# A change to a kernel

A Trainium2 kernel in raw Bass. Each change is traced through the code before it is run; then its result is given, and at the end why.

## The inputs

From the reference program:

~~~python
kernel_name = 'mk_conv_attn_hybrid_d2_conv_nchw512_r4_dbc99f'
~~~

The reference program's inputs, by name, type and shape:

~~~text
x: float32 [16, 128, 28, 28]
L0_conv_dw_w: float32 [128, 1, 3, 3]
L0_conv_dw_b: float32 [128]
L0_conv_bn1_g: float32 [128]
L0_conv_bn1_b: float32 [128]
L0_conv_bn1_m: float32 [128]
L0_conv_bn1_v: float32 [128]
L0_conv_pw_w: float32 [128, 128, 1, 1]
L0_conv_pw_b: float32 [128]
L0_conv_bn2_g: float32 [128]
L0_conv_bn2_b: float32 [128]
L0_conv_bn2_m: float32 [128]
L0_conv_bn2_v: float32 [128]
L1_attn_Wq: float32 [128, 128]
L1_attn_Wk: float32 [128, 128]
L1_attn_Wv: float32 [128, 128]
L1_ffn_Wr: float32 [128, 8]
L1_ffn_W1: float32 [8, 128, 512]
L1_ffn_b1: float32 [8, 512]
L1_ffn_W2: float32 [8, 512, 128]
L1_ffn_b2: float32 [8, 128]
~~~

## The kernel

This version passes the check below. Parts that the changes do not touch are left out, as marked.

~~~python
from contextlib import ExitStack
import concourse.bass as bass
from concourse import mybir
F32 = mybir.dt.float32
F16 = mybir.dt.float16
BF16 = mybir.dt.bfloat16
I32 = mybir.dt.int32
U32 = mybir.dt.uint32
ALU = mybir.AluOpType
ACT = mybir.ActivationFunctionType
AX = mybir.AxisListType
P = 128
IMAGES, SIDE = 16, 28
L = SIDE * SIDE
# ... lines 15 to 26 left out
E, HID = 8, 512
# ... lines 28 to 37 left out
BANK = 512
DEEP = 4
EARLY_IMAGES = 13
EARLY = -(-(2 * EARLY_IMAGES * L - E * (TILE - 1)) // TILE)
LATE = TILES - EARLY
HELD = IMAGES - 2
AHEAD = 4
KNOWN = -(-((2 * EARLY_IMAGES * L + E * (TILE - 1)) // TILE + 1) // DEEP) * DEEP
FETCHED, ROW_BUFFERS = 6, 8
SUM_DEEP, SUM_AHEAD = 4, 2
STORE_BATCHES = 4
TAKE = 16
STORE_DEEP = STORE_BATCHES * DEEP
HELD_AT = (0, 12)
LATE_TABLES_AT = 26
LATE_PARTS = 6
PADS_AT = 44
# ... lines 55 to 62 stand in the diff
LOGITS = NT * P
NORMS = 2 * NT + 1
STEPS = IMAGES + 3
OVER_FIRST = (IMAGES * L - 2 * E * HID) // L
assert max(WEIGHTS_AT) < OVER_FIRST + 3 < 10
LOOP_FROM, LOOP_TO = 10, IMAGES - 2
SUM_PARTS = 7
DVE_STEPS = {"x": 4, "norm": 7, "z": 15}
def build(nc, a, out):
    xs16 = nc.dram_tensor("dispatched_rows", (XROWS, ROW), F16, kind="Internal").ap()
    xs = xs16.bitcast(U32)
    ys = nc.dram_tensor("expert_rows", (2 * TOKENS, P), F32, kind="Internal").ap()
    planes = nc.dram_tensor("conv_planes", (2, 2, P, PLANE), F16, kind="Internal").ap()
    x_img = a["x"].rearrange("b c h w -> b c (h w)")
    out_img = out.rearrange("b c h w -> b c (h w)")
    with ExitStack() as ctx:
# ... lines 79 to 82 left out
        psum = [ctx.enter_context(nc.psum_tensor(f"pair_{n}", [P, 2 * BANK], F32)) for n in "abcd"]
        pa, pb, pc, pd = psum
# ... lines 85 to 87 left out
        before = sb("before", [P, P], BF16)
# ... lines 89 to 100 left out
        avg_all = sb("avg_all", [P, P], F32)
# ... lines 102 to 145 left out
        staged = t2_all[:, IMAGES * L - 2 * E * HID:IMAGES * L].rearrange("p (n e h) -> p n e h", n=2, e=E)
# ... lines 147 to 180 left out
        tanh = sb("tanh", [P, 2, DEEP, 2], F32)
        share = sb("share", [P, 2, DEEP, 2], F32)
        dest = sb("dest", [P, STORE_BATCHES, DEEP, 2], I32)
        w1_place = w1[:, :, :].rearrange("p n c -> p (n c)").bitcast(F32)
        w2_place = w2[:, :, :].rearrange("p n c -> p (n c)").bitcast(F32)
        fetched = p1_area[0:TT, :].rearrange("p (u t k d) -> p u t k d", u=FETCHED, t=NT, k=2)
        later = w1_place[0:TT, 0:(ROW_BUFFERS - FETCHED) * 2 * NT * P].rearrange("p (u t k d) -> p u t k d", u=ROW_BUFFERS - FETCHED, t=NT, k=2)
        ysum = w2_place[0:TT, 0:SUM_DEEP * NT * P].rearrange("p (u t d) -> p u t d", u=SUM_DEEP, t=NT)
        o = seen_g[:, 0:2 * SUM_DEEP * L].bitcast(F32).rearrange("p (u l) -> p u l", u=SUM_DEEP)
        S = {n: sem(n) for n in (
            "w_loaded", "dw_loaded", "pool_const", "w_turned", "w_copied", "consts_ready", "bn_var", "bn_root",
            "dve_taps", "taps_ready", "dve_set", "b2_split", "b2_moved",
            "x_loaded_0", "x_loaded_1", "again_0", "again_1", "gstat_ready", "gmean_ready", "gvar_ready", "xn_ready", "xhi_ready", "xlo_ready", "high_out", "plane_out", "stacked_0", "stacked_1", "tile_gate", "plane_gate", "conv_ready",
            "h1_ready", "pwm_ready", "pw_ready", "h2_ready", "x1_ready",
            "stats1_ready", "stats2_ready", "var_ready", "root_ready", "norm_ready",
            "t1_ready", "xn1_ready", "xnt_ready", "xt_ready",
# ... lines 197 to 203 stand in the diff
            "h_ready", "g_ready", "g_hi_ready", "ghl_ready", "arg_ready", "tanh_ready", "gate_ready",
            "dest_ready", "y_ready", "y_copied", "stored_0", "stored_1", "stored_2", "stored_3",
            "yl_loaded_0", "yl_loaded_1", "yl_loaded_2", "yl_loaded_3", "yl_loaded_4", "yl_loaded_5", "yl_loaded_6", "yl_loaded_7", "ysum_ready", "yt_ready", "o_ready", "out_0", "out_1", "out_2", "out_3",
        )}
        def rows_of(i):
            b = i % ROW_BUFFERS
            return fetched[:, b] if b < FETCHED else later[:, b - FETCHED]
        block = ctx.enter_context(nc.Block())
        PAIRS = IMAGES // 2
        def some(value):
            return not (isinstance(value, int) and value <= 0)
        class Step:
            def __init__(self, k, j, u, held=False):
                self.k, self.j, self.u, self.held = k, j, u, held
            def image(self, d):
                if isinstance(self.k, int) and not 0 <= self.k - d < IMAGES:
                    return None
                if isinstance(self.k, int) and self.held != (d == 4 and self.k - d >= HELD):
# ... lines 222 to 228 left out
            for k in range(LOOP_FROM):
                body(Step(k, k // 2, k % 2))
            with eng.Fori(LOOP_FROM // 2, LOOP_TO // 2) as j:
                body(Step(2 * j, j, 0))
                body(Step(2 * j + 1, j, 1))
            for k in range(LOOP_TO, end):
                body(Step(k, k // 2, k % 2))
        def weights_of(step):
            return WEIGHTS_AT.get(step.k, ()) if isinstance(step.k, int) else ()
        def table(engine, entries, t, count, most):
            if isinstance(t, int):
                count = min(count, TILES - t)
            return nc.values_load_multi_w_load_instructions(
                entries[0:1, bass.ds(t, count)], engines=[engine], min_val=0, max_val=most,
                skip_runtime_bounds_check_because="VectorE has bounded every entry of the tables")[1]
        def batch_of(t):
# ... lines 245 to 250 stand in the diff
        def _(sp):
            sp.dma_start(xb[:, 0, :], x_img[0]).then_inc(S["x_loaded_0"], 16)
            with nc.allow_non_contiguous_dma(reason="small parameters"):
                for s in range(PARTS):
                    rows_of_part = slice(s * GROUP_CHANNELS, (s + 1) * GROUP_CHANNELS)
                    sp.dma_start(dw_w[rows_of_part, :, :], a["L0_conv_dw_w"].rearrange("(g p) k h w -> p g (k h w)", p=GROUP_CHANNELS)).then_inc(S["dw_loaded"], 16)
                sp.dma_start(xb[:, 1, :], x_img[1]).then_inc(S["x_loaded_1"], 16)
                for n, name in enumerate(("L1_attn_Wq", "L1_attn_Wk", "L1_attn_Wv")):
                    sp.dma_start(w_raw[:, n, :], a[name]).then_inc(S["w_loaded"], 16)
                sp.dma_start(w_raw[:, 3, :], a["L0_conv_pw_w"].rearrange("o c h w -> o (c h w)")).then_inc(S["w_loaded"], 16)
                sp.dma_start(wr[:, :], a["L1_ffn_Wr"]).then_inc(S["w_loaded"], 16)
                sp.dma_start(b2_raw[:, :], a["L1_ffn_b2"].rearrange("(k e) d -> k (e d)", k=1)).then_inc(S["w_loaded"], 16)
            sp.dma_start(x1[:, 0, :], x_img[0]).then_inc(S["again_0"], 16)
            sp.dma_start(x1[:, 1, :], x_img[1]).then_inc(S["again_1"], 16)
            def stage_weights(n):
                sp.dma_start(staged[:, 0, n, :], a["L1_ffn_W1"][n]).then_inc(S[f"staged_{n // 2}"], 16)
                sp.dma_start(staged[:, 1, n, :].rearrange("p (f d) -> p f d", f=FC),
                             a["L1_ffn_W2"][n].rearrange("(f p) d -> p f d", p=P)).then_inc(S[f"staged_{n // 2}"], 16)
# ... lines 269 to 277 left out
            def stack_high(i, j, u):
                if some(64 * j):
                    gate(f"stacked_{u}", 64 * j)
                if some(i - 1):
                    gate("conv_ready", i - 1)
                gate("xhi_ready", i + 1)
                sp.dma_start(planes[u, 0], plane[:, 0, :]).then_inc(S["high_out"], 16)
            def stack_low(i, u):
                gate("high_out", 16 * i + 16)
                for s in (0, 2):
                    stack_part(s, u)
                gate("xlo_ready", i + 1)
                sp.dma_start(planes[u, 1], plane[:, 1, :]).then_inc(S["plane_out"], 16)
                gate("plane_out", 16 * i + 16)
                for s in (1, 3):
                    stack_part(s, u)
            def stack_part(s, u):
                sp.dma_start(stacked[s * GROUP_CHANNELS:(s + 1) * GROUP_CHANNELS, u, :, :],
# ... lines 296 to 304 stand in the diff
                    i, _, u = step.image(3)
                    sp.wait_ge(S["t2_ready"], i + 1)
                    if isinstance(i, int) and i == OVER_FIRST:
                        sp.wait_ge(S["w_lo_ready"], 2 * E)
                    sp.dma_start(t2_all[:, bass.ds(i * L, L)], t2[:, u, :]).then_inc(S[f"t2_kept_{u}"], 16)
                    if not isinstance(i, int) or i + 2 < IMAGES:
                        sp.dma_start(x1[:, u, :], x_img[bass.ds(i + 2, 1)].rearrange("a c l -> c (a l)")).then_inc(S[f"again_{u}"], 16)
                if step.image(0):
                    i, _, u = step.image(0)
                    stack_low(i, u)
                if step.image(0) and (not isinstance(step.k, int) or step.k + 2 < IMAGES):
# ... lines 316 to 321 stand in the diff
                    if step.k == SPARE_AT:
                        pad_spare_tiles()
            steps(sp, body, STEPS - 1)
            sp.wait_ge(S["b2_split"], 2)
            sp.dma_start(b2[0:1, :], b2_tmp[:, 0, :]).then_inc(S["b2_moved"], 16)
            sp.dma_start(b2[1:2, :], b2_tmp[:, 1, :]).then_inc(S["b2_moved"], 16)
            tiles_at = {}
            def take_rows(t):
                count = min(DEEP, TILES - t)
                tiles_at.update(zip(range(t, t + count), table(mybir.EngineType.SP, tile_row, t, count, XROWS - TILE)))
            def load_tile(t):
                q, half = batch_of(t)
                slot = t % DEEP
                if some(2 * (t - DEEP + 1)):
                    sp.wait_ge(S["h_ready"], 2 * (t - DEEP + 1))
                sp.dma_start_transpose(xrt[:, slot, :, :], xs16[bass.ds(tiles_at[t], TILE), 0:2 * P]).then_inc(S[f"xrt_loaded_{slot}"], 16)
                if slot == 0 and some(q - 1):
# ... lines 339 to 346 left out
            def load_y(i):
                if some(i + 1 - ROW_BUFFERS):
# ... lines 349 to 357 left out
            for t in range(AHEAD, TILES):
                if PADS_AT <= t < PADS_AT + E:
                    place_pad(t - PADS_AT)
                if t == EARLY:
                    sp.wait_ge(S["sent_0"], 16 * 2 * NT * PAIRS)
                    sp.wait_ge(S["sent_1"], 16 * 2 * NT * PAIRS)
# ... lines 364 to 379 left out
        def _(pool):
# ... lines 381 to 404 left out
            const(G.memset(avg_all[:], 1.0 / P))
# ... lines 406 to 431 left out
            def gate(name, value):
                pool.wait_ge(S[name], value)
                pool.sem_inc(S["gates"], 1)
            rows_end = pool.to_reg(XROWS - 1)
            table_end = pool.to_reg(2 * TOKENS - 1)
            def body(step):
                if step.image(0):
                    i, _, u = step.image(0)
                    gate("xhi_ready", i + 1)
                    G.tensor_tensor(padx[:, 1, 1:1 + SIDE, 1:1 + SIDE], xn64[:, :].rearrange("p (h w) -> p h w", w=SIDE),
                                    padx[:, 0, 1:1 + SIDE, 1:1 + SIDE], ALU.subtract).then_inc(S["xlo_ready"], 1)
# ... lines 443 to 448 left out
            def rows_whole(i):
                gate("lo_ready", i + 1)
                gate("rows_ready", i + 1)
# ... lines 452 to 472 left out
        @block.tensor
        def _(pe):
            T = nc.tensor
            pe.wait_ge(S["pool_const"], FIRST_CONSTS)
            def turn_weights():
                pe.wait_ge(S["pool_const"], POOL_CONSTS)
                pe.wait_ge(S["w_loaded"], 16 * W_LOADS)
                for n in range(4):
                    last = T.transpose(pa[:, n * P:(n + 1) * P], w_raw[:, n, :], ident[:])
                last.then_inc(S["w_turned"], 1)
                pe.wait_ge(S["gvar_ready"], 1)
                T.matmul(pc[:, 0:E], avg_all[:], wr[:], start=True, stop=True).then_inc(S["w_turned"], 1)
                pe.wait_ge(S["w_copied"], 2)
            def group_mean(i):
                if some(i - 2):
# ... lines 488 to 503 stand in the diff
            def conv(step, i, j, u, first, end):
                if first == 0:
                    if step.image(3):
                        gate("seen_ready", NT * (i - 2) + 5)
                    gate("taps_ready", 1)
                    gate(f"stacked_{u}", 64 * j + 64)
                for tap in range(first, end):
                    ky, kx = tap // 3, tap % 3
                    for h in range(2):
                        for g in range(PARTS):
                            last = T.matmul(pa[g * GROUP_CHANNELS:(g + 1) * GROUP_CHANNELS, h * BANK:h * BANK + HALF], tap_w[:, g, tap, :],
                                            stacked_rows[:, u, g, ky + 14 * h:ky + 14 * h + 14, kx:kx + SIDE],
                                            start=(tap == 0), stop=(tap == TAPS - 1), tile_position=(0, g * GROUP_CHANNELS))
# ... lines 517 to 523 stand in the diff
                pe.wait_ge(S["pwm_ready"], i + 1)
                pe.wait_ge(S["h1_ready"], i + 1)
                for h in range(2):
# ... lines 527 to 532 stand in the diff
                for t in range(NT):
                    last = T.transpose(pb[0:TT, t * P:(t + 1) * P], x1[:, u, t * TT:(t + 1) * TT], ident[:])
                last.then_inc(S["t1_ready"], 1)
            def turn_xn(i):
                pe.wait_ge(S["xn1_ready"], i + 1)
                for t in range(NT):
                    last = T.transpose(pb[:, t * P:t * P + TT], xn[:, t, :], ident[0:TT, 0:TT])
                last.then_inc(S["xnt_ready"], 1)
            def project(pair, w, ready):
                for c0, c1 in ((0, BANK), (BANK, L)):
                    last = T.matmul(pair[:, c0:c1], w_t[:, w, :], xt[:, c0:c1], start=True, stop=True)
                last.then_inc(S[ready], 1)
            def queries(step, i):
                if step.image(4):
                    pe.wait_ge(S["rank_read"], i - 1)
                pe.wait_ge(S["xt_ready"], i + 1)
                project(pb, 0, "q_ready")
# ... lines 550 to 553 left out
            def values(i):
                if some(i):
                    pe.wait_ge(S["t2_ready"], i)
                pe.wait_ge(S["xt_ready"], i + 1)
                for t in range(NT):
                    last = T.matmul(pc[0:TT, t * P:(t + 1) * P], xt[:, t * TT:(t + 1) * TT], w_t[:, 2, :], start=True, stop=True)
                last.then_inc(S["v_ready"], 1)
            def scores(step, i, ts):
                for t in ts:
# ... lines 563 to 566 left out
                    if t == 1:
                        pe.wait_ge(S["sv_ready"], i + 1)
                        if step.image(0):
                            pe.wait_ge(S["gvar_ready"], i + 4)
                    if 2 <= t < 6:
                        pe.wait_ge(S["seen_ready"], i * NT + t - 1)
                    if t == 6:
                        pe.wait_ge(S["seen_ready"], i * NT + t)
                    for c0 in range(0, width, BANK):
                        c1 = min(c0 + BANK, width)
                        last = T.matmul(score_pair(t)[0:TT, c0:c1], sk[:, t * TT:(t + 1) * TT], sq[:, t * TT + c0:t * TT + c1], start=True, stop=True)
                    last.then_inc(S["score_ready"], 1)
            def attend(i):
                pe.wait_ge(S["tri_ready"], i + 1)
                pe.wait_ge(S["sv_ready"], i + 1)
                for h in range(2):
                    tiles = [t for t in range(NT) if t * TT < (h + 1) * HALF]
                    for t in tiles:
                        l0 = max(t * TT, h * HALF)
# ... lines 586 to 594 stand in the diff
                    T.transpose(pd[0:TT, t * P:(t + 1) * P], t2[:, u, t * TT:(t + 1) * TT], ident[:])
            def logits(u):
                for t in range(NT):
                    last = T.matmul(pd[0:TT, LOGITS + t * E:LOGITS + (t + 1) * E], t2[:, u, t * TT:(t + 1) * TT], wr_c[:], start=True, stop=True)
                last.then_inc(S["t2t_ready"], 1)
            def rank(i, pair):
                pe.wait_ge(S["chosen_ready"], i + 1)
                T.matmul(pair[:, 0:(NT + 1) * E], before[0:TT, :], chosen[:, :], start=True, stop=False)
                for t in range(NT):
                    n_after = NT - t
                    last = T.matmul(pair[:, (t + 1) * E:(NT + 1) * E].rearrange("p (t e) -> p t e", e=E), ones[0:TT, :],
                                    chosen[:, t * E:(t + 1) * E].rearrange("p (k e) -> p k e", k=1).broadcast_to([TT, n_after, E]),
                                    start=False, stop=(t == NT - 1))
# ... lines 608 to 621 stand in the diff
                if add:
                    turn_x1(step, add[0], add[2])
                if att:
                    scores(step, att[0], (2, 3, 4, 5))
                if cnv:
                    conv(step, *cnv, 0, 2)
                if att:
                    scores(step, att[0], (6,))
                if cnv:
# ... lines 631 to 640 stand in the diff
                    rank(moe[0], pb)
                if add:
# ... lines 643 to 648 stand in the diff
            def held_t2(i):
                pe.wait_ge(S["h2_ready"], IMAGES)
                pe.wait_ge(S["rank_read"], i)
                pe.wait_ge(S["xn2_ready"], i)
                pe.wait_ge(S["t2_ready"], i + 1)
                for t in range(NT):
                    T.transpose(pa[0:TT, t * P:(t + 1) * P], t2[:, i % 2, t * TT:(t + 1) * TT], ident[:])
                for t in range(NT):
                    last = T.matmul(pa[0:TT, LOGITS + t * E:LOGITS + (t + 1) * E], t2[:, i % 2, t * TT:(t + 1) * TT], wr_c[:], start=True, stop=True)
                last.then_inc(S["t2t_ready"], 1)
            pe.wait_ge(S["tables_early"], 1)
            pe.wait_ge(S["b2_moved"], 32)
            pe.wait_ge(S["w_lo_ready"], 2 * E)
            pe.wait_ge(S["rank_read"], HELD)
            pe.wait_ge(S["xn2_ready"], HELD)
            def hidden(t):
                w0 = experts[t] * HID
                hp, slot = (pb, pc)[t % 2], t % DEEP
                if some(2 * (t - 1)):
                    pe.wait_ge(S["g_ready"], 2 * (t - 1))
                pe.wait_ge(S[f"xrt_loaded_{slot}"], 16 * (t // DEEP) + 16)
                for f in range(FC):
                    for m, (wp, xp) in enumerate(((0, 0), (0, 1), (1, 0))):
                        last = T.matmul(hp[:, f * TILE:(f + 1) * TILE], w1[:, wp, bass.ds(w0 + f * P, P)],
# ... lines 673 to 675 left out
            def output(t):
                w0, c0 = experts[t] * HID, experts[t] * P
                if some(t - 1):
                    pe.wait_ge(S["y_copied"], t - 1)
                pe.wait_ge(S["ghl_ready"], 2 * t + 2)
                for s in range(2):
                    b0 = (t % 2) * BANK + s * P
                    dst = pd[:, b0:b0 + P]
                    T.matmul(dst, two_rows[:], b2[:, bass.ds(c0, P)], start=True, stop=False)
                    for f in range(FC):
                        for m, (wp, gp) in enumerate(((0, 0), (1, 0), (0, 1))):
                            last = T.matmul(dst, ghl[:, t % 2, gp, f * TILE + s * P:f * TILE + (s + 1) * P],
# ... lines 688 to 698 left out
            for t in range(TILES):
                for i in range(HELD, IMAGES):
                    if t == HELD_AT[i - HELD]:
                        held_t2(i)
                    if t == HELD_AT[i - HELD] + 8:
                        pe.wait_ge(S["xn2_ready"], i + 1)
# ... lines 705 to 710 left out
            def turn_sum(i):
                if some(i + 1 - SUM_DEEP):
                    pe.wait_ge(S["o_ready"], i + 1 - SUM_DEEP)
                pe.wait_ge(S["ysum_ready"], i + 1)
                for t in range(NT):
                    last = T.transpose(psum[i % SUM_DEEP][:, t * P:t * P + TT], ysum[:, i % SUM_DEEP, t, :], ident[0:TT, 0:TT])
# ... lines 717 to 720 left out
        def _(act):
            A = nc.scalar
            with nc.allow_non_contiguous_dma(reason="small parameters"):
                for n, name in enumerate(CHANNEL_PARAMETERS):
# ... lines 725 to 730 left out
            def halves(pair):
                return pair[:, :].rearrange("p (h c) -> p h c", h=2)[:, :, 0:HALF]
            def normalise(i, u):
                if some(i):
                    act.wait_ge(S["xlo_ready"], i)
                A.activation(xn64[:, :], xb[:, u, :], ACT.Identity, scale=gs[:, 22:23], bias=shift[:, GN:GN + 1]).then_inc(S["xn_ready"], 1)
            def high_plane(i):
                if some(16 * i):
                    act.wait_ge(S["plane_out"], 16 * i)
                elif isinstance(i, int):
# ... lines 741 to 744 left out
            def first_relu(i):
                if isinstance(i, int) and i == 0:
                    act.wait_ge(S["consts_ready"], 1)
                if some(i):
# ... lines 749 to 752 left out
            def second_relu(i):
                if some(i):
                    act.wait_ge(S["x1_ready"], i)
                act.wait_ge(S["pw_ready"], i + 1)
                A.activation(h2[:, :].rearrange("p (h c) -> p h c", h=2), halves(pd), ACT.Relu,
                             scale=bn[:, 1, 6:7], bias=bn[:, 1, 7:8]).then_inc(S["h2_ready"], 1)
            def norm_rows(out_, pair, n0, ts, done, width=P):
                for t in ts:
                    last = A.activation(out_[:, t, 0:width], pair[0:TT, t * P:t * P + width], ACT.Identity,
# ... lines 762 to 764 left out
            def copy_xt(i):
                if some(i):
                    act.wait_ge(S["v_ready"], i)
                act.wait_ge(S["xnt_ready"], i + 1)
                A.activation(xt[:, :].rearrange("p (t k) -> p t k", k=TT), pb[:, 0:NT * P].rearrange("p (t k) -> p t k", k=P)[:, :, 0:TT],
                             ACT.Copy).then_inc(S["xt_ready"], 1)
            def see(i, ts):
                for t in ts:
                    if t == 0:
                        if some(i):
                            act.wait_ge(S["att_ready"], i)
                    act.wait_ge(S["score_ready"], i * NT + t + 1)
                    A.activation(seen[:, t * L + t * TT:(t + 1) * L], score_pair(t)[0:TT, 0:L - t * TT], ACT.Sign).then_inc(S["seen_ready"], 1)
            def over_threshold(out_, pair, i, ready, done):
                act.wait_ge(S[ready], i + 1)
                A.activation(out_, pair[:, 0:L], ACT.Relu, bias=below_qk[:, 0:1]).then_inc(S[done], 1)
            def high_rows(i, j, u):
                if some(16 * 2 * NT * j):
# ... lines 783 to 791 stand in the diff
                act.wait_ge(S["var_ready"], step.k + 1)
                A.activation(root[:, :], var[:, :], ACT.Sqrt).then_inc(S["root_ready"], 1)
            def body(step):
                norm, cnv, add, att, moe = (step.image(d) for d in range(5))
                if att:
                    see(att[0], range(6))
                if step.normed():
                    deviations(step)
                if att:
                    see(att[0], (6,))
                if step.normed():
                    act.wait_ge(S["norm_ready"], step.k + 1)
                if add:
                    if some(add[0]):
                        act.wait_ge(S["xnt_ready"], add[0])
                    norm_rows(xn, pb, 0, range(NT), "xn1_ready")
                if norm:
                    normalise(norm[0], norm[2])
                    high_plane(norm[0])
                if isinstance(step.k, int) and step.k == 0:
                    block_deviations()
                if add:
                    copy_xt(add[0])
                if cnv:
                    first_relu(cnv[0])
                if moe:
                    if some(moe[0]):
# ... lines 819 to 826 stand in the diff
                    over_threshold(sk[:, :], pa, add[0], "k_ready", "sk_ready")
                    over_threshold(sq[:, :], pb, add[0], "q_ready", "sq_ready")
            steps(act, body)
            act.wait_ge(S["tables_early"], 1)
            def half_of(tensor, t, h):
                return tensor[:, t % 2, GELU_HALF * h:GELU_HALF * (h + 1), :].rearrange("p f k -> p (f k)")
            def gelu(t):
                hp = (pb, pc)[t % 2]
                if some(2 * (t - 1)):
                    act.wait_ge(S["ghl_ready"], 2 * (t - 1))
                for h in range(2):
                    act.wait_ge(S["h_ready"], 2 * t + h + 1)
                    A.activation(half_of(g, t, h), hp[:, h * BANK:(h + 1) * BANK], ACT.Gelu, scale=1.0 / WSCALE).then_inc(S["g_ready"], 1)
            def high_half(t):
                if some(t - 1):
                    act.wait_ge(S["y_ready"], t - 1)
# ... lines 843 to 853 left out
            for t in range(TILES):
                for i in range(HELD, IMAGES):
# ... lines 856 to 861 left out
                    if at + 4 <= t < at + 8:
                        norm_rows(xf, pa, NT, range(2 * (t - at - 4), min(2 * (t - at - 3), NT)), "xn2_ready", P - 1)
# ... lines 864 to 877 left out
        def _(dve):
# ... lines 879 to 901 left out
            def block_scales():
# ... lines 903 to 907 left out
                link(V.tensor_tensor(bn[:, :, 3], chan[:, 0:2], chan_bn[:, :, 2], ALU.subtract))
# ... lines 909 to 912 left out
                V.tensor_tensor(wr_c[:, :], wr[:, :], pc[:, 0:E], ALU.subtract).then_inc(S["w_copied"], 1)
                V.tensor_scalar(bn[:, 0, 2:3], bn[:, 0, 6:7], 1.0 / (WSCALE * WSCALE), None, ALU.mult).then_inc(S["consts_ready"], 1)
            def make_taps():
# ... lines 916 to 922 left out
                link(V.tensor_tensor(dw64[half:P, :, :], dw64[half:P, :, :], dw16[half:P, :, :], ALU.subtract))
# ... lines 924 to 949 left out
            def group_variance(i):
                dve.wait_ge(S["gmean_ready"], i + 1)
                V.tensor_scalar(gs[:, 14:15], pc[:, 0:1], 0.25, None, ALU.mult)
                V.tensor_scalar(gs[:, 15:16], pc[:, 1:2], 1.0 / L, EPS, ALU.mult, ALU.add)
                V.tensor_scalar(gs[:, 16:17], pc[:, 0:1], -0.25, None, ALU.mult).then_inc(S["gvar_ready"], 1)
                dve.wait_ge(S["gvar_ready"], i + 1)
                V.scalar_tensor_tensor(out=var[:, GN:GN + 1], in0=gs[:, 14:15], scalar=gs[:, 16:17], in1=gs[:, 15:16], op0=ALU.mult, op1=ALU.add)
            def token_stats(pair, n0, done):
                for t in range(NT):
                    last = V.bn_stats(st[:, 6 * (n0 + t):6 * (n0 + t) + 6], pair[0:TT, t * P:(t + 1) * P])
                last.then_inc(S[done], 1)
            def variances(link, step):
# ... lines 962 to 968 left out
                link(V.tensor_tensor(ln[:, 1, :], stats[:, 1], stats[:, 4], ALU.subtract))
# ... lines 970 to 972 left out
            def scales(link, step, pair):
# ... lines 974 to 980 left out
                if step.image(4):
                    last_channel = pair[0:TT, 0:NT * P].rearrange("p (t c) -> p c t", c=P)[:, P - 1, :]
# ... lines 983 to 986 left out
            def mask_weights(i):
                link = Chain("dve_x", DVE_STEPS["x"] * i)
                dve.wait_ge(S["h1_ready"], i + 1)
                if some(i):
# ... lines 991 to 994 left out
            def add_block(i, j, u):
                link = Chain("dve_x", DVE_STEPS["x"] * i + 2)
                dve.wait_ge(S["h2_ready"], i + 1)
# ... lines 998 to 1006 left out
            def hide_later(i):
                if some(NT * i + NT):
# ... lines 1009 to 1011 left out
            def add_attention(i, j, u):
                if some(16 * j):
# ... lines 1014 to 1016 left out
                V.tensor_tensor(t2[:, u, :].rearrange("p (t h q) -> p t h q", t=NT, h=2),
                                pc[:, :].rearrange("p (h c) -> p h c", h=2)[:, :, 0:HALF].rearrange("p h (q t) -> p t h q", t=NT),
# ... lines 1019 to 1027 left out
            def take_logits(i, pair):
                V.tensor_copy(rt[:, 10, :], pair[0:TT, LOGITS:LOGITS + NT * E]).then_inc(S["logit_read"], 1)
            def route(i, j, u, following, att):
# ... lines 1031 to 1040 left out
                if some(16 * 2 * NT * j):
                    dve.wait_ge(S[f"sent_{u}"], 16 * 2 * NT * j)
                fields = rows[:, u, :, 2 * P:ROW].bitcast(F32)
                V.tensor_scalar(fields[:, :, 0], token[:, :], 2.0, None, ALU.mult)
                V.tensor_scalar(fields[:, :, 1], rs[:, 3, :], -1.0, float(E), ALU.mult, ALU.add)
                V.tensor_tensor(fields[:, :, 2], rs[:, 2, :], rs[:, 0, :], ALU.subtract)
                link(V.tensor_scalar(token[:, :], token[:, :], float(L), None, ALU.add))
                return link
            def place(link, i, u, pair):
                dve.wait_ge(S["rank_ready"], i + 1)
                link(V.tensor_tensor(rt3(7), pair[0:TT, 0:NT * E].rearrange("p (t e) -> p t e", e=E), bc_mid(base[0:TT, :], NT), ALU.add))
                V.tensor_tensor(base[:, :], base[:, :], pair[:, NT * E:(NT + 1) * E], ALU.add).then_inc(S["rank_read"], 1)
                dve.wait_ge(S["rank_read"], i + 1)
                V.tensor_tensor(rt3(8), rt3(4), rt3(7), ALU.mult)
                link(V.tensor_tensor(rt3(9), rt3(6), rt3(7), ALU.mult))
                with nc.allow_low_precision(reason="one whole number below 2**24 and zeros in each sum"):
                    V.tensor_reduce(pos[:, u, :, 0], rt3(8), AX.X, ALU.add)
                    V.tensor_reduce(pos[:, u, :, 1], rt3(9), AX.X, ALU.add).then_inc(S["rows_ready"], 1)
                assert link.n == DVE_STEPS["z"], link.n
# ... lines 1060 to 1068 stand in the diff
                    V.scalar_tensor_tensor(out=w[:, 1, bass.ds(j * HID, HID)], in0=staged[:, stage, j, :], scalar=WSCALE,
                                           in1=w[:, 0, bass.ds(j * HID, HID)], op0=ALU.mult, op1=ALU.subtract).then_inc(S["w_lo_ready"], 1)
            def body(step):
# ... lines 1072 to 1079 stand in the diff
                    dve.wait_ge(S["t2t_ready"], moe[0] + 1)
                    token_stats(pd, NT, "stats2_ready")
                if add:
                    dve.wait_ge(S["t1_ready"], add[0] + 1)
                    token_stats(pb, 0, "stats1_ready")
                if step.normed():
                    variances(norm_link, step)
                if moe:
                    take_logits(moe[0], pd)
                if step.normed():
                    scales(norm_link, step, pd)
                if isinstance(step.k, int) and step.k == 0:
                    block_variances()
                    make_taps()
                    block_scales()
                if att:
                    hide_later(att[0])
                if moe:
                    z_link = route(*moe, following, att)
                else:
                    for part in range(SUM_PARTS):
# ... lines 1101 to 1108 stand in the diff
                    place(z_link, moe[0], moe[2], pb)
# ... lines 1110 to 1119 stand in the diff
                    early_tables()
            def counts(link, from_, shift_, compare, into):
                link(V.scalar_tensor_tensor(out=tsmall[:, 0, :], in0=descend[:, :], scalar=float(REGION), in1=from_, op0=ALU.mult, op1=ALU.add))
                link(V.tensor_scalar(tsmall[:, 1, :], tsmall[:, 0, :], -float(E * REGION + shift_), None, ALU.add))
                link(V.tensor_tensor(over, bc_last(tsmall[:, 1, :], MAXT), tcount[:, :, :], compare))
                link(V.tensor_reduce(into, over, AX.X, ALU.add))
            def summed(link, numbers, into, n):
                sums = tbig[:, 0, 0:n * n].rearrange("p (a b) -> p a b", a=n)
                link(V.tensor_tensor(sums, upto[:, 0:n, 0:n], bc_mid(numbers, n), ALU.mult))
                link(V.tensor_reduce(into, sums, AX.X, ALU.add))
            def tile_experts(link, ends, t0, count, runs):
                ended = tbig[:, 0, 0:count * runs].rearrange("p (t e) -> p t e", e=runs)
                link(V.tensor_tensor(ended, bc_last(tile_no[:, 0:count], runs), bc_mid(ends, count), ALU.is_ge))
                V.tensor_reduce(tile_expert[:, t0:t0 + count], ended, AX.X, ALU.add)
            def tile_rows(link, skips, t0, count, first, runs):
# ... lines 1135 to 1142 left out
            def early_tables():
# ... lines 1144 to 1151 left out
                V.tensor_tensor(used[:, 1:E], tsmall[:, 5, 1:E], tsmall[:, 5, 0:E - 1], ALU.subtract)
# ... lines 1153 to 1157 left out
            def late_tables(part):
# ... lines 1159 to 1167 left out
                elif part == 2:
                    V.tensor_tensor(late[:, 2, 0:runs], ends, starts[:, 0:runs], ALU.subtract)
                    link(V.tensor_tensor(late[:, 3, 0:runs], starts[:, 1:runs + 1], ends, ALU.subtract))
# ... lines 1171 to 1183 left out
            def split_b2():
                V.tensor_scalar(b2_tmp[:, 0, :], b2_raw[:, :], WSCALE, None, ALU.mult).then_inc(S["b2_split"], 1)
                dve.wait_ge(S["b2_split"], 1)
                V.scalar_tensor_tensor(out=b2_tmp[:, 1, :], in0=b2_raw[:, :], scalar=WSCALE, in1=b2_tmp[:, 0, :],
                                       op0=ALU.mult, op1=ALU.subtract).then_inc(S["b2_split"], 1)
# ... lines 1189 to 1192 left out
            def fields(q, half):
# ... lines 1194 to 1196 left out
                if some(uses):
# ... lines 1198 to 1203 left out
                V.scalar_tensor_tensor(out=arg[:, half, 0:count, :], in0=mine[:, half, 0:count, :], scalar=0.5, in1=f[:, :, :, 2],
                                       op0=ALU.subtract, op1=ALU.mult).then_inc(S["arg_ready"], 1)
                V.tensor_tensor(dest[:, place, 0:count, :], mine[:, half, 0:count, :], f[:, :, :, 0], ALU.add).then_inc(S["dest_ready"], 1)
            def split(t):
                for h in range(2):
                    dve.wait_ge(S["g_hi_ready"], 2 * t + h + 1)
                    V.tensor_tensor(ghl[:, t % 2, 1, h * 2 * TILE:(h + 1) * 2 * TILE], gv(t, h),
                                    ghl[:, t % 2, 0, h * 2 * TILE:(h + 1) * 2 * TILE], ALU.subtract).then_inc(S["ghl_ready"], 1)
# ... lines 1212 to 1216 left out
            def gated(t):
# ... lines 1218 to 1221 left out
                b0 = (t % 2) * BANK
                V.tensor_tensor(y[:, t % STORE_DEEP, :, :], pd[:, b0:b0 + 2 * P].rearrange("p (s c) -> p s c", s=2),
# ... lines 1224 to 1256 left out
            def sum_rows(i):
                if some(i + 1 - SUM_DEEP):
# ... lines 1259 to 1261 left out
            def add_rows(i):
                dve.wait_ge(S["yt_ready"], i + 1)
                if some(16 * (i // SUM_DEEP)):
# ... lines 1265 to 1293 left out
~~~

## The check

Each version is built for the chip and then run in the instruction-level simulator with its race detector on. The run must end, and the outputs must be finite and agree with the reference within bounds. A version can fail by a data race, a semaphore race, a deadlock, NaN or inf, wrong values, a read of memory that it has not written, or a refusal by the build. The simulator fills memory that was never written with NaN and refuses most reads of bytes that still belong to an earlier tile.

## Change 1, to the kernel above

~~~diff
--- before.py
+++ after.py
@@ -55,8 +55,11 @@
 POOL_CONSTS, FIRST_CONSTS = 31, 5
 W_LOADS = 16
 GELU_HALF = FC // 2
-WEIGHTS_AT = {2: (0, 1), 3: (2, 3), 4: (4, 5), 5: (6,), 6: (7,)}
-LOADS_AT = {0: (0, 1), 1: (2, 3), 2: (4, 5), 3: (6, 7)}
+WEIGHTS_AT = {1: (0, 1, 2, 3), 2: (4, 5), 3: (6, 7)}
+FIRST_WEIGHTS = 4
+HIGH_AT = {2: (0, 1, 2, 3), 3: (4, 5), 4: (6, 7)}
+HIGH_OF = {n: k for k, ns in HIGH_AT.items() for n in ns}
+LOADS_AT = {0: (0, 1, 2, 3), 1: (4, 5), 2: (6, 7)}
 SPARE_AT = 4
 CHANNEL_PARAMETERS = ("dw_b", "pw_b", "bn1_g", "bn1_b", "bn1_m", "bn1_v", "bn2_g", "bn2_b", "bn2_m", "bn2_v")
 GN = 2 * NT
@@ -197,7 +200,7 @@
             "q_ready", "k_ready", "v_ready", "sq_ready", "sk_ready", "sv_ready",
             "score_ready", "seen_ready", "tri_ready", "att_ready", "t2_ready", "t2_kept_0", "t2_kept_1",
             "t2t_ready", "logit_read", "xn2_ready", "hi_ready", "lo_ready", "chosen_ready", "rank_ready", "rank_read",
-            "rows_ready", "sent_0", "sent_1", "gates", "staged_0", "staged_1", "staged_2", "staged_3", "w_mean", "w_centred", "b1_loaded", "w_hi_ready", "w_lo_ready",
+            "rows_ready", "sent_0", "sent_1", "gates", "staged_0", "staged_1", "staged_2", "staged_3", "w_mean", "w_centred", "b1_loaded_2", "b1_loaded_3", "b1_loaded_4", "w_hi_ready", "w_lo_ready",
             "dve_w", "dve_x", "dve_norm", "dve_z", "dve_tab", "dve_b",
             "dve_early", "early_kept", "tables_early", "tables_late", "pad_ready", "padded",
             "xrt_loaded_0", "xrt_loaded_1", "xrt_loaded_2", "xrt_loaded_3", "fields_0", "fields_1",
@@ -245,6 +248,9 @@
             return t // DEEP, t // DEEP % 2
         def store_uses(b, tiles=TILES):
             return sum(1 for t in range(tiles) if t // DEEP % STORE_BATCHES == b)
+        def mean_place(n):
+            pair = (pb, pc, pd, pd)[n // 2]
+            return pair[:, n % 2 * BANK:(n % 2 + 1) * BANK]
         def score_pair(t):
             return pa if t in (0, 2, 4) else pc
         @block.sync
@@ -296,9 +302,6 @@
                              planes[u, s % 2].rearrange("(g p) x -> p g x", p=GROUP_CHANNELS)).then_inc(S[f"stacked_{u}"], 16)
             def body(step):
                 j = step.j
-                for n in weights_of(step):
-                    sp.wait_ge(S["w_mean"], n + 1)
-                    sp.dma_start(staged[P - 1:P, 0, n, :], a["L1_ffn_b1"][n:n + 1]).then_inc(S["b1_loaded"], 16)
                 if step.image(0):
                     stack_high(*step.image(0))
                 if step.image(3):
@@ -316,6 +319,9 @@
                     i, _, u = step.image(0)
                     sp.wait_ge(S["xn_ready"], i + 1)
                     sp.dma_start(xb[:, u, :], x_img[bass.ds(i + 2, 1)].rearrange("a c l -> c (a l)")).then_inc(S[f"x_loaded_{u}"], 16)
+                for n in weights_of(step):
+                    sp.wait_ge(S["w_mean"], n + 1)
+                    sp.dma_start(staged[P - 1:P, 0, n, :], a["L1_ffn_b1"][n:n + 1]).then_inc(S[f"b1_loaded_{HIGH_OF[n]}"], 16)
                 if isinstance(step.k, int):
                     for n in LOADS_AT.get(step.k, ()):
                         stage_weights(n)
@@ -488,16 +494,15 @@
                     pe.wait_ge(S["sv_ready"], i - 2)
                 pe.wait_ge(S["gstat_ready"], i + 1)
                 T.matmul(pc[:, 0:2], group_avg[:], gs[:, 8:10], start=True, stop=True).then_inc(S["gmean_ready"], 1)
-            def weight_mean(n, k):
-                pe.wait_ge(S[f"staged_{n // 2}"], 64)
-                if n == WEIGHTS_AT[k][0]:
-                    pe.wait_ge(S["h2_ready"], k - 1)
-                    if some(n):
+            def weight_means(ns, k):
+                for n in ns:
+                    pe.wait_ge(S[f"staged_{n // 2}"], 64)
+                    if k == 1 and n == ns[0]:
+                        pe.wait_ge(S["gvar_ready"], 2)
+                    if k > 1 and n == ns[0]:
+                        pe.wait_ge(S["h2_ready"], k - 1)
                         pe.wait_ge(S["w_centred"], n)
-                    if k >= 5:
-                        pe.wait_ge(S["xn2_ready"], k - 4)
-                h = n - WEIGHTS_AT[k][0]
-                T.matmul(pd[:, h * BANK:(h + 1) * BANK], avg_all[:], staged[:, 0, n, :], start=True, stop=True).then_inc(S["w_mean"], 1)
+                    T.matmul(mean_place(n), avg_all[:], staged[:, 0, n, :], start=True, stop=True).then_inc(S["w_mean"], 1)
             def gate(name, value):
                 pe.wait_ge(S[name], value)
                 pe.sem_inc(S["tile_gate"], 1)
@@ -517,7 +522,7 @@
                 if end == TAPS:
                     last.then_inc(S["conv_ready"], 1)
             def pointwise(step, i):
-                if weights_of(step):
+                if len(weights_of(step)) == 2:
                     pe.wait_ge(S["w_centred"], weights_of(step)[-1] + 1)
                 if step.image(4):
                     pe.wait_ge(S["xn2_ready"], i - 2)
@@ -527,6 +532,8 @@
                     last = T.matmul(pd[:, h * BANK:h * BANK + HALF], pw_masked[:], h1[:, h * HALF:(h + 1) * HALF], start=True, stop=True)
                 last.then_inc(S["pw_ready"], 1)
             def turn_x1(step, i, u):
+                if isinstance(i, int) and i == 0:
+                    pe.wait_ge(S["w_centred"], FIRST_WEIGHTS)
                 if some(i):
                     pe.wait_ge(S["sq_ready"], i)
                 pe.wait_ge(S["x1_ready"], i + 1)
@@ -586,9 +593,7 @@
                         last = T.matmul(pc[:, h * BANK + l0 - h * HALF:h * BANK + HALF], sv[:, t * P:(t + 1) * P],
                                         seen[:, t * L + l0:t * L + (h + 1) * HALF], start=(t == 0), stop=(t == tiles[-1]))
                 last.then_inc(S["att_ready"], 1)
-            def turn_t2(step, i, u):
-                if weights_of(step):
-                    pe.wait_ge(S["w_centred"], weights_of(step)[-1] + 1)
+            def turn_t2(i, u):
                 pe.wait_ge(S["h2_ready"], min(i + 3, IMAGES) if isinstance(i, int) else i + 3)
                 pe.wait_ge(S["t2_ready"], i + 1)
                 for t in range(NT):
@@ -608,14 +613,14 @@
                 last.then_inc(S["rank_ready"], 1)
             def body(step):
                 norm, cnv, add, att, moe = (step.image(d) for d in range(5))
-                for n in weights_of(step):
-                    weight_mean(n, step.k)
                 if norm:
+                    if isinstance(step.k, int) and step.k == 2:
+                        pe.wait_ge(S["w_centred"], FIRST_WEIGHTS)
                     group_mean(norm[0])
                 if isinstance(step.k, int) and step.k == 0:
                     turn_weights()
                 if moe:
-                    turn_t2(step, moe[0], moe[2])
+                    turn_t2(moe[0], moe[2])
                     logits(moe[2])
                 if att:
                     scores(step, att[0], (0, 1))
@@ -631,10 +636,14 @@
                     conv(step, *cnv, 2, 7)
                 if att:
                     attend(att[0])
+                if len(weights_of(step)) == 2:
+                    weight_means(weights_of(step), step.k)
                 if add:
                     turn_xn(add[0])
                 if cnv:
                     conv(step, *cnv, 7, 9)
+                if len(weights_of(step)) == 4:
+                    weight_means(weights_of(step)[:2], step.k)
                 if add:
                     values(add[0])
                 if moe:
@@ -643,6 +652,8 @@
                     keys(step, add[0])
                 if cnv:
                     pointwise(step, cnv[0])
+                if len(weights_of(step)) == 4:
+                    weight_means(weights_of(step)[2:], step.k)
                 if add:
                     queries(step, add[0])
             steps(pe, body)
@@ -783,9 +794,9 @@
                     act.wait_ge(S[f"sent_{u}"], 16 * 2 * NT * j)
                 act.wait_ge(S["xn2_ready"], i + 1)
                 A.activation(rows[:, u, :, 0:P], xf[:, :, :], ACT.Identity).then_inc(S["hi_ready"], 1)
-            def high_weights(j, last_loaded):
+            def high_weights(j):
                 act.wait_ge(S["w_centred"], j + 1)
-                act.wait_ge(S["b1_loaded"], 16 * last_loaded + 16)
+                act.wait_ge(S[f"b1_loaded_{HIGH_OF[j]}"], 16 * len(HIGH_AT[HIGH_OF[j]]))
                 A.activation(w1[:, 0, bass.ds(j * HID, HID)], staged[:, 0, j, :], ACT.Copy, scale=WSCALE).then_inc(S["w_hi_ready"], 1)
                 A.activation(w2[:, 0, bass.ds(j * HID, HID)], staged[:, 1, j, :], ACT.Copy, scale=WSCALE).then_inc(S["w_hi_ready"], 1)
             def deviations(step):
@@ -819,8 +830,8 @@
                         act.wait_ge(S["lo_ready"], moe[0])
                     norm_rows(xf, pd, NT, range(NT), "xn2_ready", P - 1)
                     high_rows(*moe)
-                for n in weights_of(step):
-                    high_weights(n, weights_of(step)[-1])
+                for n in HIGH_AT.get(step.k, ()) if isinstance(step.k, int) else ():
+                    high_weights(n)
                 if cnv:
                     second_relu(cnv[0])
                 if add:
@@ -1060,9 +1071,9 @@
             def low_rows(i, u):
                 dve.wait_ge(S["hi_ready"], i + 1)
                 V.tensor_tensor(rows[:, u, :, P:2 * P], xf[:, :, :], rows[:, u, :, 0:P], ALU.subtract).then_inc(S["lo_ready"], 1)
-            def centre_weights(j, h):
+            def centre_weights(j):
                 dve.wait_ge(S["w_mean"], j + 1)
-                V.tensor_tensor(staged[0:P - 1, 0, j, :], staged[0:P - 1, 0, j, :], pd[0:P - 1, h * BANK:(h + 1) * BANK], ALU.subtract).then_inc(S["w_centred"], 1)
+                V.tensor_tensor(staged[0:P - 1, 0, j, :], staged[0:P - 1, 0, j, :], mean_place(j)[0:P - 1, :], ALU.subtract).then_inc(S["w_centred"], 1)
             def low_weights(j):
                 dve.wait_ge(S["w_hi_ready"], 2 * j + 2)
                 for w, stage in ((w1, 0), (w2, 1)):
@@ -1072,8 +1083,6 @@
                 norm, cnv, add, att, moe = (step.image(d) for d in range(5))
                 following = step.image(-1) if not isinstance(step.k, int) or step.k + 1 < IMAGES else None
                 norm_link = Chain("dve_norm", DVE_STEPS["norm"] * step.k)
-                for h, n in enumerate(weights_of(step)):
-                    centre_weights(n, h)
                 if norm:
                     group_variance(norm[0])
                 if moe:
@@ -1101,8 +1110,18 @@
                         group_sums(part, following)
                     if att:
                         add_attention(*att)
+                    if len(weights_of(step)) == 2:
+                        for n in weights_of(step):
+                            centre_weights(n)
+                if isinstance(step.k, int) and step.k == 1:
+                    split_b2()
                 if cnv:
                     mask_weights(cnv[0])
+                if len(weights_of(step)) == 4:
+                    for n in weights_of(step)[:2]:
+                        centre_weights(n)
+                for n in HIGH_AT.get(step.k, ()) if isinstance(step.k, int) else ():
+                    low_weights(n)
                 if add:
                     spikes(sv[:, :], pc[0:TT, 0:NT * P], add[0], V_THRESH, "v_ready", "sv_ready")
                 if moe:
@@ -1110,10 +1129,9 @@
                     low_rows(moe[0], moe[2])
                 if cnv:
                     add_block(*cnv)
-                for n in weights_of(step):
-                    low_weights(n)
-                if isinstance(step.k, int) and step.k == 2:
-                    split_b2()
+                if len(weights_of(step)) == 4:
+                    for n in weights_of(step)[2:]:
+                        centre_weights(n)
                 if isinstance(step.k, int) and step.k == EARLY_IMAGES + 3:
                     keep_early()
                 if isinstance(step.k, int) and step.k == EARLY_IMAGES + 4:
~~~

### Trace

1. Hunks in order.
- Tables: `WEIGHTS_AT` becomes 1:(0,1,2,3), 2:(4,5), 3:(6,7). `HIGH_AT` is one step later. `LOADS_AT` becomes 0:(0..3), 1:(4,5), 2:(6,7).
- Semaphores: `b1_loaded` splits into `_2`, `_3`, `_4`.
- `mean_place`: n=0,1 use the pb banks, 2,3 the pc banks, 4,5 and 6,7 the pd banks.
- SP: b1 loads move from the head of the body to just before `stage_weights`.
- PE: `weight_means` replaces `weight_mean`; new `w_centred` waits in `turn_x1` and before `group_mean` at step 2; the wait in `turn_t2` is gone; the `pointwise` wait is limited to pairs; calls move.
- ACT: `high_weights` runs from `HIGH_AT`.
- DVE: `centre_weights` moves and reads `mean_place`; `low_weights` moves before `spikes`; `split_b2` moves to step 1.

2. Names and counts. `HIGH_OF` gives 0..3→2, 4,5→3, 6,7→4, so all three new semaphores exist. The list holds roughly 130 names, under the 256 on the core, of which some are reserved. `max(WEIGHTS_AT)` is 3 and OVER_FIRST = (12544-8192)//784 = 5, so the assert holds.

3. Does each step find its weights loaded? Each `staged_{n//2}` receives two n times two DMAs, or 64, and PE waits for the full 64. Step 1 uses n 0..3 (SP step 0), step 2 uses 4,5 (SP step 1), step 3 uses 6,7 (SP step 2). Each load is issued a step earlier.

4. Step 1 on PE: `group_mean(1)` writes pc[:,0:2], conv(0) writes pa, means 0,1 write pb banks 0,1, pointwise(0) writes pd, means 2,3 write pc banks 0,1. Prior readers of pc are DVE's `wr_c` subtraction, covered by `w_copied` 2, and `group_variance(1)`, whose last pc read increments `gvar_ready` to 2. PE waits on `gvar_ready` 2 before mean 0, so also before mean 2. The printed lines put nothing in pb earlier. `avg_all` is covered by `POOL_CONSTS` in `turn_weights`.

5. DVE step 1: `mask_weights(0)`, centre 0,1, `add_block(0)`, centre 2,3. Can this close a cycle? Mean 1 precedes pointwise on PE, so centre 0,1 needs only conv(0) finished. pointwise(0) needs `pwm_ready` 1 from `mask_weights`, already before. `add_block(0)` needs `h2_ready` 1, from ACT after pointwise. Means 2,3 come after pointwise and need no further DVE act. No cycle.

6. Could centring collide on a bank? centre(0) reads pb bank 0 while PE may write mean 1 into pb bank 1; centre(2) reads pc bank 0 while mean 3 writes bank 1. The Trainium skill's PSUM page makes collisions per bank and quadrant, so these are clean. Who next writes pc? `group_mean(2)`, now behind `w_centred` 4. Who next writes pb? `turn_x1(0)` at step 2, behind `w_centred` 4. Both holes are closed by those lines.

7. SP step 1: after the stack and xb loads, waits for `w_mean` 1..4, then b1 loads. `w_mean` 4 needs h1, pointwise(0), `staged_1` and stacked_0; the loads for the last two were issued by SP earlier. The b1 DMA writes partition 127 after PE has read it; centring writes partitions 0..126, so they are disjoint. SP then issues loads for 4,5, which PE needs in step 2 only. Image 1's planes are stacked earlier in the same SP body.

8. Step 2 on PE: conv(1) taps 0..6, then means 4,5 with `h2_ready` 1 and `w_centred` 4. pd's last reader was `second_relu(0)`, which increments `h2_ready` to 1. The conv group is open in pa, a different bank, so `start=True` in pd does not disturb its bits. Next, `turn_xn(0)`, taps 7,8, values, keys, and pointwise(1) waits `w_centred` 6 before overwriting pd.
DVE centres 4,5 in the non-moe branch, before `mask_weights(1)`. Mean 5 does not depend on that mask. Closed.

9. High parts at step 2: ACT runs `first_relu(1)`, then `high_weights(0..3)`, waiting `w_centred` up to 4 and `b1_loaded_2` 64. Four DMAs make exactly 64, a full count, so no partial completion meets the wait. DVE `low_weights(0..3)` waits `w_hi_ready` 2,4..8 and sits after `mask_weights(1)`. Does ACT need anything DVE issues later? Up to that point ACT needs var_ready, norm_ready, xlo_ready, plane_out, xnt_ready, pw_ready and conv_ready 2. var_ready and norm_ready come earlier on DVE; conv(1) needs `turn_xn(0)`, which needs ACT's `xn1_ready`. None needs spikes or `add_block(1)`. The b1 bytes reach DVE's read through ACT's wait.

10. Step 3: add_attention(0) on DVE waits `att_ready` 1, and PE's `attend(0)` precedes means 6,7. Those wait `h2_ready` 2, `w_centred` 6, `staged_3` 64. DVE then centres 6,7; pointwise(2) waits 8. SP waits `t2_ready` 1 in its step 3 before b1 for 6,7; nobody needs that b1 until ACT step 4. `high_weights(4,5)` needs `b1_loaded_3` 32, issued in SP step 2. Counts match.

11. Step 4: `turn_t2` lost its `w_centred` wait. Could it overwrite pd under centre 7? pointwise(2) already waited `w_centred` 8, and `turn_t2(0)` waits `h2_ready` 3 for pd's relu read. Safe.
ACT does norm_rows and high_rows for image 0, then `high_weights(6,7)` with `b1_loaded_4` 32. DVE `low_weights(6,7)` waits 14,16 before spikes(2) and `place`. `route` has run already, and ACT's predecessors `xn2_ready` and conv_ready 4 need nothing later on DVE. `lo_ready` is not waited for image 0.

12. Later steps: `HIGH_AT.get` and `weights_of` are guarded by an int k, so the Fori body gains nothing. The rewrite of the staged area by t2_all at image 5 (step 8) waits `w_lo_ready` 16, reached in step 4.

13. `split_b2` at step 1: is `b2_raw` there? DVE's `wr_c` subtraction in step 0 reads PE's `w_turned` matmul, and PE had waited `16 * W_LOADS`. The order is inherited even if no direct wait is printed; the exact DVE wait is in left-out lines. `b2_split` 1 and 2 still order the halves, and SP waits 2 after its steps.

14. Aliases: the staged slots 2..7 are filled a step sooner, w1/w2 columns for n≥2 are written sooner, and `b2_tmp` sooner. Whether another early buffer shares those bytes stands in left-out declarations, so nothing is concluded. The chain counters gain no links: the moved V instructions do not call `link`.

15. Weighing: no printed ordering hole, no cycle, no partial semaphore wait. The riskiest access is the means in pb and pc, closed by `pe.wait_ge(S["w_centred"], FIRST_WEIGHTS)` in both places and by `gvar_ready` 2 beforehand. What remains is an unseen alias with the earlier staging. The forecast is a pass.

Verdict before the run: it passes the check (chance of passing: 83 in 100).

### Result

The version passed the check. It also gave the right result on a Trainium2 chip.

## Why change 1 passed

A near version failed with a semaphore race:

~~~text
SemaphoreRace: SP (I-139) increments semaphore 175:b1_loaded from 64 to 80 and is not ordered after Activation (I-17712)'s wait for it >= 64, which can be met by SP (I-107) (incremented it to 16), SP (I-109) (incremented it to 32), SP (I-111) (incremented it to 48), SP (I-113) (incremented it to 64) and also by SP (I-109) (incremented it to 32), SP (I-111) (incremented it to 48), SP (I-113) (incremented it to 64) and this update: on hardware the wait may pass after either.
~~~

From that version to this one:

~~~diff
--- before.py
+++ after.py
@@ -59,5 +59,5 @@
 FIRST_WEIGHTS = 4
 HIGH_AT = {2: (0, 1, 2, 3), 3: (4, 5), 4: (6, 7)}
-LOADED = {0: 4, 1: 4, 2: 4, 3: 4, 4: 6, 5: 6, 6: 8, 7: 8}
+HIGH_OF = {n: k for k, ns in HIGH_AT.items() for n in ns}
 LOADS_AT = {0: (0, 1, 2, 3), 1: (4, 5), 2: (6, 7)}
 SPARE_AT = 4
@@ -201,5 +201,5 @@
             "score_ready", "seen_ready", "tri_ready", "att_ready", "t2_ready", "t2_kept_0", "t2_kept_1",
             "t2t_ready", "logit_read", "xn2_ready", "hi_ready", "lo_ready", "chosen_ready", "rank_ready", "rank_read",
-            "rows_ready", "sent_0", "sent_1", "gates", "staged_0", "staged_1", "staged_2", "staged_3", "w_mean", "w_centred", "b1_loaded", "w_hi_ready", "w_lo_ready",
+            "rows_ready", "sent_0", "sent_1", "gates", "staged_0", "staged_1", "staged_2", "staged_3", "w_mean", "w_centred", "b1_loaded_2", "b1_loaded_3", "b1_loaded_4", "w_hi_ready", "w_lo_ready",
             "dve_w", "dve_x", "dve_norm", "dve_z", "dve_tab", "dve_b",
             "dve_early", "early_kept", "tables_early", "tables_late", "pad_ready", "padded",
@@ -322,5 +322,5 @@
                 for n in weights_of(step):
                     sp.wait_ge(S["w_mean"], n + 1)
-                    sp.dma_start(staged[P - 1:P, 0, n, :], a["L1_ffn_b1"][n:n + 1]).then_inc(S["b1_loaded"], 16)
+                    sp.dma_start(staged[P - 1:P, 0, n, :], a["L1_ffn_b1"][n:n + 1]).then_inc(S[f"b1_loaded_{HIGH_OF[n]}"], 16)
                 if isinstance(step.k, int):
                     for n in LOADS_AT.get(step.k, ()):
@@ -797,5 +797,5 @@
             def high_weights(j):
                 act.wait_ge(S["w_centred"], j + 1)
-                act.wait_ge(S["b1_loaded"], 16 * LOADED[j])
+                act.wait_ge(S[f"b1_loaded_{HIGH_OF[j]}"], 16 * len(HIGH_AT[HIGH_OF[j]]))
                 A.activation(w1[:, 0, bass.ds(j * HID, HID)], staged[:, 0, j, :], ACT.Copy, scale=WSCALE).then_inc(S["w_hi_ready"], 1)
                 A.activation(w2[:, 0, bass.ds(j * HID, HID)], staged[:, 1, j, :], ACT.Copy, scale=WSCALE).then_inc(S["w_hi_ready"], 1)
~~~

The place most easily broken is ACT's wait for the bias rows before `high_weights`. At step 2 it needs the four b1 DMAs that SP issues in step 1. SP's step 2 issues the next b1 DMA after its stacking waits, the wait for `xn_ready` and `sp.wait_ge(S["w_mean"], n + 1)`; what ACT raises for the first two comes from `normalise(2)` and `high_plane(2)`, before `high_weights(0)`. Mean 4 on PE waits for `h2_ready` 1, which ACT's `second_relu(0)` raises in step 1, before `high_weights(0)` in step 2. Nothing therefore holds the fifth DMA behind ACT's wait.

In the near version both used `b1_loaded`. The message says SP's 64 to 80 increment could replace that of I-107, so the wait for 64 could pass with the first row not landed. I-107, I-109, I-111 and I-113 are likely rows 0 to 3, and I-139 row 4.

Here `S[f"b1_loaded_{HIGH_OF[n]}"]` gives each batch its own semaphore. `b1_loaded_2` receives 4 × 16 = 64 in all, and the other two receive 32 each. ACT waits for exactly those totals, so no other increment can meet a wait. The rule is in the message, and the DMA skill page warns likewise of DMAs in flight sharing one semaphore.

The old kernel shared `b1_loaded` safely: its first mean of step k waited for `h2_ready` k-1, raised by ACT after the previous step's `high_weights`.

The trace in hindsight. The forecast was right. Step 9 decided it: "Four DMAs make exactly 64, a full count", with step 10 giving 32 for `b1_loaded_3` and step 11 giving 32 for `b1_loaded_4`. Neither it nor step 15 said why the split is needed, namely that the b1 DMAs for rows 4 and 5 may be issued before ACT's wait passes and before the first four have landed. Step 15 ranked the pb and pc means as riskiest; the near run points at the b1 semaphore. Steps 13 and 14 rested on left-out lines, the `b2_raw` wait and the aliases of earlier-filled buffers; the pass settles both for the simulator, and the chip run gave the right result. The near version on a chip: not run.

To carry over. When DMA batches are moved earlier than the engine that waits for them, check whether a later batch on the same semaphore is ordered neither after that wait nor after the increments it counts; if so, a cumulative count is unsafe, while one semaphore per batch, waited to its full total, is ordered.
